# A change to a kernel

A Trainium2 kernel in raw Bass. Each change is traced through the code before it is run; then its result is given, and at the end why.

## The inputs

From the reference program:

~~~python
kernel_name = 'mk_cond_seq_d1_seqx_r4_e9ce3f'
~~~

The reference program's inputs, by name, type and shape:

~~~text
x: float32 [2, 1024, 288]
cond_1152: float32 [2, 288]
L0_cond_w_adaln: float32 [288, 1728]
L0_cond_b_adaln: float32 [1728]
L0_cond_w_qkv: float32 [288, 864]
L0_cond_b_qkv: float32 [864]
L0_cond_w_proj: float32 [288, 288]
L0_cond_b_proj: float32 [288]
L0_cond_w_gate: float32 [288, 4]
L0_cond_w1: float32 [4, 288, 1152]
L0_cond_b1: float32 [4, 1152]
L0_cond_w2: float32 [4, 1152, 288]
L0_cond_b2: float32 [4, 288]
~~~

## The kernel

This version passes the check below. Parts that the changes do not touch are left out, as marked.

~~~python
import math
from contextlib import ExitStack
import concourse.bass as bass
from concourse import mybir
ALU = mybir.AluOpType
ACT = mybir.ActivationFunctionType
AX = mybir.AxisListType
F32 = mybir.dt.float32
F32R = mybir.dt.float32r
F16 = mybir.dt.float16
I32 = mybir.dt.int32
U32 = mybir.dt.uint32
P = 128
B, N, C = 2, 1024, 288
T = B * N
NT = T // P
NH, HD = 16, 18
# ... lines 18 to 20 left out
NG = NH // GH
GG = B * NG
GC = GH * HD
HALF = N // 2
KT = N // P
QT = HALF // P
# ... lines 27 to 46 left out
def split_weights(eng, hi, lo, raw, done):
# ... lines 48 to 51 left out
    for i, q in enumerate((1, 3)):
        s = slice(q * HP, q * HP + REM)
# ... lines 54 to 61 left out
def rounds(*stages, extra=None):
    for r in range(min(0, *(d for d, _ in stages)), NT + max(d for d, _ in stages)):
# ... lines 64 to 68 left out
def build_kernel(nc, x, cond, w_adaln, b_adaln, w_qkv, b_qkv, w_proj, b_proj, w_gate, w1, b1, w2, b2, out):
    outer = ExitStack()
    def sb(stack, name, shape, dt=F32):
        return stack.enter_context(nc.sbuf_tensor(name, shape, dt))
    def far(stack, name, shape, dt=F32):
        return stack.enter_context(nc.sbuf_tensor(name, shape, dt, side="right"))
    def pb(stack, name, shape, dt=F32):
# ... lines 76 to 82 left out
    with outer:
# ... lines 84 to 99 left out
        with before_experts:
# ... lines 101 to 103 left out
            with setup_and_attention:
                v_aug = sb(setup_and_attention, "v_aug", [P, NT, NH, HA])
                wqk = (sb(setup_and_attention, "wqk_raw", [P, 3, 2, GC]),
                       sb(setup_and_attention, "wqk_hi", [P, 3, 2, GH, HP], F32R),
                       sb(setup_and_attention, "wqk_lo", [P, 2, 2, GH, HP], F32R),
                       sb(setup_and_attention, "bqk", [P, GG, 2]),
                       sem(setup_and_attention, "w_ld"), sem(setup_and_attention, "w_split"),
                       sem(setup_and_attention, "bias_ld"))
                heads = HeadParts(nc, sb, sem, setup_and_attention, x_hi, x_lo, wqk)
                late.stage_in(heads.parts)
                setup(nc, sb, pb, sem, xt, cond, w_adaln, b_adaln, w_qkv, b_qkv, x_hi, x_lo, mod_late, g_mlp, ident,
                      half_neg, v_aug, wqk, heads, outputs_in.tiles)
                late.projection_weights(far, before_experts)
                attention(nc, sb, pb, sem, w_qkv, ident, v_aug, wqk, heads, o_dram, late, outputs_in, mod_late)
# ... lines 118 to 137 left out
class LateWeights:
# ... lines 139 to 197 left out
    def store_expert_biases(self, eng):
        eng.wait_ge(self.tail_ld, 48)
        eng.wait_ge(self.eb_ok, 2)
        for e in range(NE):
            s = slice(e * HT, (e + 1) * HT)
# ... lines 203 to 207 left out
    def load_tail_chunk(self, eng, i):
        c = slice(i * C, (i + 1) * C)
# ... lines 210 to 220 left out
    def store_tail_chunk(self, eng, i):
        c = slice(i * C, (i + 1) * C)
# ... lines 223 to 256 left out
    def load_piece(self, eng, e, i):
# ... lines 258 to 261 left out
        if i < 3:
            c = slice(i * self.PIECE, (i + 1) * self.PIECE)
# ... lines 264 to 268 left out
        else:
            r = slice((i - 3) * self.PIECE, (i - 2) * self.PIECE)
            eng.dma_start(buf[:, :, 0:C], self.w2[e, r].rearrange("(k p) n -> p k n", p=P))\
               .then_inc(self.piece_ld[i % 2], 16)
    def piece(self, e, i):
        (w1s, w2s), raw = self.places[e], self.raw(e, i)
        if i < 3:
            c = slice(i * self.PIECE, (i + 1) * self.PIECE)
            hi, lo = (w[:, :, c] for w in w1s)
        else:
            r = slice(3 * (i - 3), 3 * (i - 2))
# ... lines 280 to 284 left out
    def piece_high(self, act, e, i):
        raw, hi, _ = self.piece(e, i)
# ... lines 287 to 293 left out
    def split_piece(self, pool, e, i):
        raw, hi, _ = self.piece(e, i)
# ... lines 296 to 306 left out
def split_group_weights(eng, wqk, g):
    wqk_raw, wqk_hi, wqk_lo, _, w_ld, w_split, _ = wqk
# ... lines 309 to 315 left out
    for i, q in enumerate((1, 3)):
        r = slice(q * HP, q * HP + REM)
# ... lines 318 to 320 left out
class HeadParts:
    Q_LO, Q_HI, K_HI, K_LO = range(4)
    BLOCK = 64
    MAX_ROW = 3 * HD
# ... lines 325 to 337 left out
    def ones_rows(self, pool, i):
        for hh in range(2):
            s = slice(hh * self.BLOCK + HP, (hh + 1) * self.BLOCK)
            pool.memset(f32(self.stacks[i][s, :, 1]), 1.0).then_inc(self.ones_ok, 1)
            pool.wait_ge(self.ones_ok, 2 * i + hh + 1)
    def products(self, g, a, half, bank, some=slice(0, len(PRODUCTS))):
# ... lines 344 to 366 left out
    def load_stack(self, eng, g, some=range(GH)):
        eng.wait_ge(self.parts_ok, self.parts_count(g, 3))
        eng.wait_ge(self.ones_ok, 2 * min(g + 1, self.STACKS))
        kinds = (slice(self.Q_HI, self.K_HI + 1), slice(self.Q_HI, self.K_LO + 1, 2), slice(self.Q_LO, self.K_HI + 1, 2))
        for h in some:
            for q, kind in enumerate(kinds):
                row = (h % 2) * self.BLOCK + q * HD
# ... lines 374 to 376 left out
def setup(nc, sb, pb, sem, xt, cond, w_adaln, b_adaln, w_qkv, b_qkv, x_hi, x_lo, mod_late, g_mlp, ident, half_neg, v_aug,
          wqk, heads, h):
# ... lines 379 to 381 left out
    with ctx:
# ... lines 383 to 436 left out
        def _(sp):
            for b in range(B):
                sp.dma_start(cond_t[:, :, b], cond[b].rearrange("(k p) -> p k", p=KC)).then_inc(cond_ld, 16)
            for part, cols in enumerate((slice(0, EARLY), slice(EARLY, MOD))):
# ... lines 441 to 457 left out
            heads.load_stack(sp, 0, (0, 1))
        @block.gpsimd
        def _(pool):
# ... lines 461 to 472 left out
            for i in range(2):
                heads.ones_rows(pool, i)
            def roots(b):
                s = slice(b * KT, (b + 1) * KT)
# ... lines 477 to 485 left out
            def first_group(r):
# ... lines 487 to 491 left out
                if r - 2 in UNITS_AT:
                    heads.low(pool, 0, UNITS_AT.index(r - 2))
            rounds((2, add_shift), extra=first_group)
        @block.scalar
        def _(act):
# ... lines 497 to 514 left out
            def first_group(r):
                if r - 1 in UNITS_AT:
# ... lines 517 to 519 left out
                    heads.high(act, 0, u, mod_ps[u % 2])
                    heads.whole(act, 0, u, mod_ps[u % 2])
            rounds((5, high_part), (3, remainder), (0, normalise), extra=first_group)
            heads.load_stack(act, 0, (2, 3))
        @block.vector
        def _(dve):
# ... lines 526 to 543 left out
            def variances(b):
                s = slice(b * KT, (b + 1) * KT)
                dve.wait_ge(mv_ok, (b + 1) * KT)
                nc.vector.tensor_scalar(veps[:, s], mv[:, s, 1], LN_EPS, None, ALU.add).then_inc(veps_ok, 1)
            def shifts(b):
                s = slice(b * KT, (b + 1) * KT)
# ... lines 550 to 570 left out
            def scale(t):
                dve.wait_ge(xn_ok, t + 1)
                if t >= 2:
                    dve.wait_ge(h_ok, t - 1)
                nc.vector.tensor_tensor(xm[:, t % 2], xn[:, t % 2], mod_early[:, t // KT, SC_MSA:SC_MSA + C],
                                        ALU.mult).then_inc(xm_ok, 1)
            def low_parts(t):
                s = slice(t * P, (t + 1) * P)
                dve.wait_ge(hi_ok, t + 1)
                nc.vector.tensor_tensor(x_lo[:, :, s], t_ps[t % 3][:, 0:2], f32(x_hi[:, 0:2, s]), ALU.subtract)
                nc.vector.tensor_tensor(x_hi[2 * HP:P, 2, s], t_ps[t % 3][2 * HP:P, 2], f32(x_hi[2 * HP:P, 2, s]),
                                        ALU.subtract).then_inc(lo_ok, 1)
            def values(t):
                dve.wait_ge(v_mm, t + 1)
                nc.vector.tensor_tensor(v_aug[:, t, :, 0:HD], v_ps[t % 2][:, 0:C].rearrange("p (h d) -> p h d", d=HD),
                                        bv[:].rearrange("p (h d) -> p h d", d=HD), ALU.add).then_inc(v_ok, 1)
            def beside(r):
                if 2 * B + r < len(MOD_BLOCKS):
                    modulation(2 * B + r)
                for i in (2 * r, 2 * r + 1):
                    if i < KT:
                        tile_stats(KT + i)
                    if 0 <= i - 2 < KT:
                        tile_moments(KT + i - 2)
                if r == 5:
                    variances(1)
                if r == 6:
                    shifts(1)
            rounds((12, values), (6, low_parts), (1, scale), extra=beside)
        @block.tensor
        def _(pe):
            def modulation(i):
                b, j = MOD_BLOCKS[i]
                if i in (0, 2 * B):
                    pe.wait_ge(wa_ld[i // (2 * B)], 32)
                if i >= 3:
                    pe.wait_ge(mod_ok, i - 2)
                for k in range(KN):
                    rows = slice(0, KC + (k == KN - 1))
                    mm = nc.tensor.matmul(mod_ps[i % 3][:, 0:C], silu_b[rows, k, b], wa[rows, k, j * C:(j + 1) * C],
                                          start=(k == 0), stop=(k == KN - 1))
                mm.then_inc(mod_mm, 1)
            pe.wait_ge(silu_ok, KN + 1)
            for i in range(2 * B):
                modulation(i)
            pe.wait_ge(const_ok, 3)
            pe.wait_ge(wv_ok, 4)
            def transposes(t):
                pe.wait_ge(rem_ok, t + 1)
                if t >= 3:
                    pe.wait_ge(lo_ok, t - 2)
                for k in range(3):
                    mm = nc.tensor.transpose(t_ps[t % 3][:, k], h[:, t % 4, k * P:(k + 1) * P], ident[:])
                mm.then_inc(t_ok, 1)
            def values(t):
                pe.wait_ge(lo_ok, t + 1)
                if t >= 2:
                    pe.wait_ge(v_ok, t - 1)
                for i, (xs, xk, ws, wk) in enumerate(PRODUCTS):
                    mm = nc.tensor.matmul(v_ps[t % 2][:, 0:C], (x_hi, x_lo)[xs][:, xk, t * P:(t + 1) * P],
                                          (wv_hi, wv_lo)[ws][:, wk], start=(i == 0), stop=(i == 6))
                mm.then_inc(v_mm, 1)
            def beside(r):
                if 2 * B + r < len(MOD_BLOCKS):
                    modulation(2 * B + r)
                if r in UNITS_AT:
                    u = UNITS_AT.index(r)
                    if u == 0:
                        pe.wait_ge(w_split, 4)
                        pe.wait_ge(mod_ok, len(MOD_BLOCKS))
                    if u >= 2:
                        pe.wait_ge(heads.proj_ok, u - 1)
                    pe.wait_ge(lo_ok, QT * (u // 2 + 1))
                    heads.multiply(0, u, mod_ps[u % 2])
            rounds((11, values), (4, transposes), extra=beside)
STEPS = 2 * KT
PAIRS = GH // 2
BLOCKS = 2 * GH * QT
PAIR_BLOCKS = 2
S_BANKS = 3
# ... lines 651 to 656 stand in the diff
    return UNITS + before + GH * st + h + sum(st > at for at in PROJ_AT if g + 2 < GG)
def proj_item(g, u):
    return u if g == 1 else score_item(g - 2, PROJ_AT[u], GH - 1) + 1
class MaxPlan:
    def __init__(self):
        self.lead, self.steps, self.last = [], [[] for _ in range(STEPS * GG)], []
        self.rows_at, self.out_at, self.count, self.block = {}, {}, 0, 0
        self.maxima(self.lead, BLOCKS)
        self.turn(self.lead, "rows", 0)
        self.maxima(self.lead, AHEAD)
        due = []
        for t, items in enumerate(self.steps):
            g, st = t // STEPS, t % STEPS
            begun = self.block // BLOCKS
            self.maxima(items, AHEAD + RATE * t + 2)
            for turn in due:
                self.turn(items, "rows", turn)
            if st == KT + 2:
                self.turn(items, "out", 2 * g)
            if st == 2 and g >= 1:
                self.turn(items, "out", 2 * g - 1)
# ... lines 678 to 683 stand in the diff
            if self.block + n > upto:
                break
            items.append((self.count, "max", self.block // BLOCKS, self.block % BLOCKS, n))
            self.block, self.count = self.block + n, self.count + 1
    def turn(self, items, kind, turn):
        (self.rows_at if kind == "rows" else self.out_at)[turn] = self.count
        items.append((self.count, kind, turn, 0, 0))
        self.count += 1
def attention(nc, sb, pb, sem, w_qkv, ident, v_aug, wqk, heads, o_dram, late, outputs_in, mod_late):
    ctx = ExitStack()
    with ctx:
        wqk_raw, _, _, _, w_ld, w_split, _ = wqk
        proj_mm, parts_ok, stack_ld = heads.proj_mm, heads.parts_ok, heads.stack_ld
        heads.stacks.append(sb(ctx, "stack2", [P, 2, 2, 2, HALF], F32R))
        stack = heads.stacks
        negmax = sb(ctx, "negmax", [P, 2, BLOCKS])
        rowmax = sb(ctx, "rowmax", [P, 2, GH * QT])
        rows_hi = sb(ctx, "rows_hi", [GH * QT, 2, P], F32R)
        rows_lo = sb(ctx, "rows_lo", [GH * QT, 2, P], F32R)
        probs = sb(ctx, "probs", [P, 2, GH, HALF])
        o_sb = sb(ctx, "o_sb", [P, 2, HALF])
        rsum = sb(ctx, "rsum", [P, 2, QT * GH])
        o_norm = sb(ctx, "o_norm", [P, 2, QT * GH, HD])
        late.tail_buffers(sb, ctx)
        s_ps = [pb(ctx, f"s_ps{i}", [P, HALF]) for i in range(S_BANKS)]
        m_ps = [pb(ctx, f"m_ps{i}", [P, 2, HALF]) for i in range(2)]
        o_ps = pb(ctx, "o_ps", [P, HALF])
        zero_ok = sem(ctx, "zero_ok")
        max_mm = sem(ctx, "max_mm")
        max_free = sem(ctx, "max_free")
        rowmax_ok = sem(ctx, "rowmax_ok")
        rows_step = sem(ctx, "rows_step")
        rows_ld = [[sem(ctx, f"rows_ld{i}_{j}") for j in range(PAIRS)] for i in range(2)]
        slot_mm = sem(ctx, "slot_mm")
        slot_free = sem(ctx, "slot_free")
        pv_free = sem(ctx, "pv_free")
        o_evac = sem(ctx, "o_evac")
        rsum_ok = sem(ctx, "rsum_ok")
        out_st = outputs_in.stored
        plan = MaxPlan()
        def max_bank(n):
            return m_ps[n % 2][:, 0]
        block = ctx.enter_context(nc.Block())
        @block.sync
        def _(sp):
            def load_w(g):
                if g < GG:
                    sp.wait_ge(w_split, 4 * g)
                    load_group_weights(sp, w_qkv, wqk_raw, w_ld, g)
            def load_stack(g):
                if g >= heads.STACKS:
                    sp.wait_ge(slot_mm, score_item(g - heads.STACKS, STEPS - 1, GH - 1) + 1)
                heads.load_stack(sp, g)
            def load_rows_of_max(g, half):
                sp.wait_ge(max_free, 2 + plan.rows_at[2 * g + half] + 1)
                for j in range(PAIRS):
                    for part, rows in enumerate((rows_hi, rows_lo)):
                        for hh in range(2):
                            row = hh * heads.BLOCK + heads.MAX_ROW + part
                            r = slice((hh * PAIRS + j) * QT, (hh * PAIRS + j + 1) * QT)
                            sp.dma_start(f32(stack[g % heads.STACKS][row:row + 1, j, 0, half])
                                         .rearrange("a (t n) -> a t n", t=QT),
                                         f32(rows[r, half]))\
                              .then_inc(rows_ld[half][j], 16)
            def store(g, half):
                sp.wait_ge(max_free, 2 + plan.out_at[2 * g + half] + 1)
                c = (g % NG) * GC
                sp.dma_start(o_dram[g // NG, half, :, :, c:c + GC],
                             o_norm[:, half].rearrange("p (t h) d -> p t (h d)", h=GH)).then_inc(out_st[half], 16)
            load_w(2)
            load_rows_of_max(0, 0)
            heads.load_stack(sp, 1, (2, 3))
            for g in range(GG):
                load_w(g + 3)
                if g >= 1:
                    store(g - 1, 1)
                load_rows_of_max(g, 1)
                if g == 1:
                    late.load_tails(sp)
                if g == 2:
# ... lines 764 to 768 left out
                if g == GG - 2:
                    for h in range(GH):
                        sp.wait_ge(stack_ld[h], 48 * GG)
# ... lines 772 to 774 left out
                if g == GG - 1:
# ... lines 776 to 778 left out
                if g + 1 < GG:
                    load_rows_of_max(g + 1, 0)
                if g + 2 < GG:
                    load_stack(g + 2)
                if g == GG - 2:
                    for i in (2, 3):
                        late.load_piece(sp, 0, i)
            for half in range(2):
                sp.wait_ge(out_st[half], 16 * (GG - 1))
            for t in range(outputs_in.BUFS):
                outputs_in.load(sp, t)
            store(GG - 1, 1)
        @block.gpsimd
        def _(pool):
            def split_w(g):
                if g < GG:
# ... lines 795 to 799 left out
            def parts(g, u):
                half, a = u // 2, u % 2
                hi, lo = ((heads.Q_HI, heads.Q_LO), (heads.K_HI, heads.K_LO))[a]
# ... lines 803 to 806 left out
                nc.gpsimd.tensor_copy(heads.parts[:, hi, half], heads.proj_f[:, u % 2]).then_inc(parts_ok, 1)
                pool.wait_ge(parts_ok, heads.parts_count(g, u) - 1)
                nc.gpsimd.tensor_tensor(heads.parts[:, lo, half], heads.proj_f[:, u % 2],
                                        f32(heads.parts[:, hi, half]), ALU.subtract).then_inc(parts_ok, 1)
            split_w(1)
            late.clear_bias_rows(nc.gpsimd)
            for g in range(1, GG):
# ... lines 814 to 816 left out
                if g == 1:
                    heads.ones_rows(pool, 2)
# ... lines 819 to 822 left out
            pool.wait_ge(slot_mm, proj_item(GG - 1, UNITS - 1) + 1)
# ... lines 824 to 827 left out
        def _(act):
            act.sem_inc(slot_free, S_BANKS)
            def project(g, u):
                k = proj_item(g, u)
                act.wait_ge(slot_mm, k + 1)
                act.wait_ge(parts_ok, heads.parts_count(g, u) - 4)
                nc.scalar.activation(heads.proj_f[:, u % 2], s_ps[k % S_BANKS][:], ACT.Identity,
                                     bias=wqk[3][:, g, u % 2:u % 2 + 1]).then_inc(slot_free, 1)
            def exponential(g, st, h):
                k = score_item(g, st, h)
                act.wait_ge(slot_mm, k + 1)
                if h == 0:
                    act.wait_ge(pv_free, 16 * g + st + 1)
                nc.scalar.activation(probs[:, st % 2, h], s_ps[k % S_BANKS][:], ACT.Exp, scale=SCALE)\
                  .then_inc(slot_free, 1)
            def out_of_bank(turn):
                act.wait_ge(pv_free, 2 + KT * (turn + 1))
                if turn >= 2:
                    act.wait_ge(max_mm, plan.out_at[turn - 2] + 1)
# ... lines 847 to 849 left out
            heads.load_stack(act, 1, (0, 1))
            for g in range(GG):
                for st in range(STEPS):
                    for h in range(GH):
                        exponential(g, st, h)
                    if st == 0 and g >= 1:
                        out_of_bank(2 * g - 1)
                    if st == KT:
                        out_of_bank(2 * g)
                    if st in PROJ_AT and g + 2 < GG:
                        project(g + 2, PROJ_AT.index(st))
            out_of_bank(2 * GG - 1)
        @block.vector
        def _(dve):
            nc.vector.memset(o_ps[:], 0.0).then_inc(zero_ok, 1)
            dve.sem_inc(max_free, 2)
            def maxima(n, turn, first, count):
                half = turn % 2
                dve.wait_ge(max_mm, n + 1)
                nc.vector.tensor_reduce(negmax[:, half, first:first + count], m_ps[n % 2][:], AX.X, ALU.max, negate=True)\
                  .then_inc(max_free, 1)
                if first + count == BLOCKS:
                    dve.wait_ge(max_free, 2 + n + 1)
# ... lines 873 to 875 left out
            def rows(n, turn):
# ... lines 877 to 884 left out
                nc.vector.tensor_tensor(rows_lo[:, half], bank[0:GH * QT, 0:P], f32(rows_hi[:, half]),
                                        ALU.subtract).then_inc(max_free, 1)
            def normalise(n, turn):
# ... lines 888 to 892 left out
                if g >= 1:
                    dve.wait_ge(out_st[half], 16 * g)
                nc.vector.tensor_tensor(o_norm[:, half], o[:, :, 0:HD],
                                        rsum[:, half].unsqueeze(2).broadcast_to([P, QT * GH, HD]),
                                        ALU.mult).then_inc(max_free, 1)
            def item(n, kind, turn, first, count):
                if kind == "max":
                    maxima(n, turn, first, count)
                elif kind == "rows":
                    rows(n, turn)
                else:
                    normalise(n, turn)
            for items in (plan.lead, *plan.steps, plan.last):
                for it in items:
                    item(*it)
        @block.tensor
        def _(pe):
            pe.sem_inc(pv_free, 2)
            def project(g, u, some):
                k = proj_item(g, u)
                if some.start == 0:
                    if u == 0:
                        pe.wait_ge(w_split, 4 * (g + 1))
                    pe.wait_ge(slot_free, k + 1)
                mm = heads.products(g, u % 2, u // 2, s_ps[k % S_BANKS][:], some)
                if some.stop == len(PRODUCTS):
                    mm.then_inc(slot_mm, 1)
            def maxima(n, turn, first, count):
                g, half = turn // 2, turn % 2
                s = g % heads.STACKS
                pe.wait_ge(max_free, n + 1)
                for i in range(count):
                    if half == 0 and (first + i) % (BLOCKS // PAIRS) == 0:
                        for hh in range(2):
                            pe.wait_ge(stack_ld[2 * ((first + i) // (BLOCKS // PAIRS)) + hh], 48 * (g + 1))
                    hh, kh, qt, j = ((first + i) % 2, (first + i) // 2 % 2, (first + i) // 4 % QT,
                                     (first + i) // (4 * QT))
                    r = slice(hh * heads.BLOCK, hh * heads.BLOCK + heads.MAX_ROW)
                    mm = nc.tensor.matmul(m_ps[n % 2][:, i], stack[s][r, j, 0, half, qt * P:(qt + 1) * P], stack[s][r, j, 1, kh],
                                          start=True, stop=True)
                mm.then_inc(max_mm, 1)
            def rows(n, turn):
                pe.wait_ge(max_free, n + 1)
                pe.wait_ge(rowmax_ok, turn + 1)
                nc.tensor.transpose(max_bank(n)[0:GH * QT, 0:P], rowmax[:, turn % 2], ident[:]).then_inc(max_mm, 1)
            def outputs(n, turn):
                pe.wait_ge(max_free, n + 1)
                pe.wait_ge(o_evac, turn + 1)
                for t in range(QT):
                    mm = nc.tensor.transpose(max_bank(n)[:, t * P:(t + 1) * P], o_sb[:, turn % 2, t * P:(t + 1) * P],
                                             ident[:])
                mm.then_inc(max_mm, 1)
            def item(n, kind, turn, first, count):
                if kind == "max":
                    maxima(n, turn, first, count)
                elif kind == "rows":
                    rows(n, turn)
                else:
                    outputs(n, turn)
            def scores(g, st, j):
                half, kt, s = st // KT, st % KT, g % heads.STACKS
                if kt == 0:
                    pe.wait_ge(rows_ld[half][j], 64 * (g + 1))
                for hh in range(2):
                    k = score_item(g, st, 2 * j + hh)
                    pe.wait_ge(slot_free, k + 1)
                    r = slice(hh * heads.BLOCK, hh * heads.BLOCK + heads.MAX_ROW + 2)
                    nc.tensor.matmul(s_ps[k % S_BANKS][:], stack[s][r, j, 1, kt // QT, (kt % QT) * P:(kt % QT + 1) * P],
                                     stack[s][r, j, 0, half], start=True, stop=True).then_inc(slot_mm, 1)
            def values(g, st):
                half, kt = st // KT, st % KT
                pe.wait_ge(slot_free, S_BANKS + score_item(g, st, GH - 1) + 1)
                if kt == 0:
                    n = 2 * g + half
                    if n == 0:
                        pe.wait_ge(zero_ok, 1)
                    else:
                        pe.wait_ge(o_evac, n)
                tile = (g // NG) * KT + kt
                for h in range(GH):
# ... lines 973 to 978 stand in the diff
                    unit, second = divmod(i - 3, 2)
                    project(1, unit, slice(4, len(PRODUCTS)) if second else slice(0, 4))
            for g in range(GG):
                for st in range(STEPS):
                    items = plan.steps[STEPS * g + st]
                    scores(g, st, 0)
                    for it in items[:1]:
                        item(*it)
                    if st >= 1:
                        values(g, st - 1)
                    elif g >= 1:
                        values(g - 1, STEPS - 1)
# ... lines 991 to 996 stand in the diff
                    for it in items[2:]:
# ... lines 998 to 1006 stand in the diff
    QUAD = P // HP
    PIECES_FROM = 11
    with ctx:
        o_in = outputs_in.tiles
        sb(ctx, "place1", [P, EXPERT_WORDS], F32R)
        late.w_raw = sb(ctx, "w_raw1", [P, 2, 3, late.PIECE])
        x_t = sb(ctx, "x2_t", [P, 2, QUAD, 3, P])
        gate_t = sb(ctx, "gate_t", [P, 2, P])
        x_in = sb(ctx, "xr", [P, DEEP, C])
        ot_hi = sb(ctx, "ot_hi", [P, 3, 3, P], F32R)
        ot_lo = sb(ctx, "ot_lo", [P, 3, 2, P], F32R)
        x1 = sb(ctx, "x1", [P, DEEP, C])
        stats = sb(ctx, "stats2", [P, 2, 6])
        mv = sb(ctx, "mv2", [P, 4, 2])
        veps = sb(ctx, "veps2", [P, NT])
        rstd = sb(ctx, "rstd2", [P, NT])
        xc = sb(ctx, "xc", [P, 3, C])
        xs = sb(ctx, "xs", [P, 3, C])
        h = sb(ctx, "h2", [P, 4, 3 * P])
        to_ps = [pb(ctx, f"to_ps{i}", [P, 3, P]) for i in range(3)]
        y_ps = [pb(ctx, f"y_ps{i}", [P, 512]) for i in range(2)]
        tx_ps = [pb(ctx, f"tx_ps{i}", [P, 3, P]) for i in range(2)]
        quad_ps, back_ps = gate_bank[:, 0:P], gate_bank[:, P:2 * P]
        xr_ld = [sem(ctx, f"xr_ld{i}") for i in range(DEEP)]
        xn_st = [sem(ctx, f"xn_st{i}") for i in range(4)]
        h_one = sem(ctx, "h_one")
        orem_ok = sem(ctx, "orem_ok")
        to_mm = sem(ctx, "to_mm")
        ohi_ok = sem(ctx, "ohi_ok")
        olo_ok = sem(ctx, "olo_ok")
        y_mm = sem(ctx, "y_mm")
        x1_ok = sem(ctx, "x1_ok")
        stat_ok = sem(ctx, "stat_ok2")
        mv_ok = sem(ctx, "mv_ok2")
        veps_ok = sem(ctx, "veps_ok2")
        rstd_ok = sem(ctx, "rstd_ok2")
        xc_ok = sem(ctx, "xc_ok")
        xs_ok = sem(ctx, "xs_ok")
        h_ok = sem(ctx, "h_ok2")
        rem_ok = sem(ctx, "rem_ok2")
        tx_mm = sem(ctx, "tx_mm")
        xt_ok = sem(ctx, "xt_ok2")
        quad_mm = sem(ctx, "quad_mm")
        quad_ok = sem(ctx, "quad_ok")
        block = ctx.enter_context(nc.Block())
        @block.sync
        def _(sp):
            def load(t):
                if t >= 4:
                    sp.wait_ge(to_mm, t - 3)
                    if t == KT:
                        for half in range(2):
                            sp.wait_ge(outputs_in.stored[half], 16 * GG)
                    outputs_in.load(sp, t)
            def load_x(t):
                if t >= DEEP:
                    sp.wait_ge(x1_ok, t - DEEP + 1)
                sp.dma_start(x_in[:, t % DEEP], xt[:, t]).then_inc(xr_ld[t % DEEP], 16)
            def store(t):
                sp.wait_ge(x1_ok, t + 1)
                sp.dma_start(ot[:, t], x1[:, t % DEEP]).then_inc(x1_st[t % DEEP], 16)
            def store_row(t):
                sp.wait_ge(rem_ok, t + 1)
                sp.dma_start(xn_dram[:, t], h[:, t % 4]).then_inc(xn_st[t % 4], 16)
            def piece(r):
                i, odd = divmod(r - PIECES_FROM, 2)
                if odd == 0 and 0 <= i < late.PIECES:
                    late.load_piece(sp, 1, i)
            rounds((13, store_row), (8, store), (2, load_x), (-2, load), extra=piece)
            for i in range(DEEP):
                sp.wait_ge(x1_st[i], 16 * len(range(i, NT, DEEP)))
            for i in range(4):
                sp.wait_ge(xn_st[i], 16 * NT // 4)
        @block.gpsimd
        def _(pool):
            nc.gpsimd.memset(h[:, :, C + 2 * REM:C + 2 * REM + 2], 1.0).then_inc(h_one, 1)
            nc.gpsimd.memset(h[:, :, C + 2 * REM + 2:3 * P], 0.0).then_inc(h_one, 1)
            def root(t):
                pool.wait_ge(veps_ok, t + 1)
                nc.gpsimd.tensor_tensor(rstd[:, t:t + 1], veps[:, t:t + 1], half_neg[:, t:t + 1], ALU.pow)\
# ... lines 1087 to 1100 left out
        def _(act):
# ... lines 1102 to 1135 left out
        def _(dve):
# ... lines 1137 to 1177 left out
        def _(pe):
# ... lines 1179 to 1227 left out
def mixture(nc, sb, pb, sem, out, xn_dram, g_mlp, ident, gate_bank, logits, late, weights, add_st):
# ... lines 1229 to 1236 left out
    with ctx:
# ... lines 1238 to 1251 left out
        with routing:
# ... lines 1253 to 1272 left out
            count = routing_buffer("r_count", [NE])
# ... lines 1274 to 1358 left out
        def _(sp):
# ... lines 1360 to 1366 left out
        def _(pool):
# ... lines 1368 to 1432 left out
        def _(act):
# ... lines 1434 to 1471 left out
        def _(dve):
# ... lines 1473 to 1476 left out
            for i in range(NE):
                for js, beat in ((slice(0, i), ALU.is_gt), (slice(i + 1, NE), ALU.is_ge)):
# ... lines 1479 to 1493 left out
            nc.vector.tensor_reduce(count[:], chosen[:], AX.X, ALU.add).then_inc(count_ok, 1)
# ... lines 1495 to 1604 left out
            def x_low(j):
                rem = slice(2 * HP, BIAS_AT)
# ... lines 1607 to 1610 left out
            def hidden_low(j):
                for c in range(UP):
                    s = slice(3 * c, 3 * (c + 1))
# ... lines 1614 to 1644 left out
        def _(pe):
# ... lines 1646 to 1648 left out
            nc.tensor.matmul(counts[:, 0:NE], before[:], count[:], start=True, stop=True)
            nc.tensor.matmul(counts[:, NE:2 * NE], ones[:], count[:], start=True, stop=True).then_inc(count_mm, 1)
# ... lines 1651 to 1734 left out
~~~

## The check

Each version is built for the chip and then run in the instruction-level simulator with its race detector on. The run must end, and the outputs must be finite and agree with the reference within bounds. A version can fail by a data race, a semaphore race, a deadlock, NaN or inf, wrong values, a read of memory that it has not written, or a refusal by the build. The simulator fills memory that was never written with NaN and refuses most reads of bytes that still belong to an earlier tile.

## Change 1, to the kernel above

~~~diff
--- before.py
+++ after.py
@@ -651,6 +651,7 @@
 AHEAD = 44
 RATE = 4
 PROJ_AT = (1, 4, 7, 10)
+WARM_FROM = 6
 UNITS = len(PROJ_AT)
 def score_item(g, st, h):
     before = sum(GH * STEPS + UNITS * (i + 2 < GG) for i in range(g))
@@ -678,6 +679,7 @@
             self.maxima(items, AHEAD + RATE * (t + 1))
             due = range(begun, self.block // BLOCKS)
         self.turn(self.last, "out", 2 * GG - 1)
+        self.last_max = max(it[0] for items in self.steps for it in items if it[1] == "max")
     def maxima(self, items, upto):
         while self.block < min(upto, 2 * GG * BLOCKS):
             n = PAIR_BLOCKS
@@ -973,6 +975,9 @@
                     mm = nc.tensor.matmul(o_ps[h * HP:h * HP + HA], v_aug[:, tile, (g % NG) * GH + h],
                                           probs[:, st % 2, h], start=(kt == 0), stop=(kt == KT - 1))
                 mm.then_inc(pv_free, 1)
+            def warm(i, count):
+                for _ in range(count):
+                    nc.tensor.matmul(m_ps[i][:, 1], stack[0][:, 0, 0, 0, 0:P], stack[0][:, 0, 1, 0], start=True, stop=True)
             for i, it in enumerate(plan.lead):
                 item(*it)
                 if 3 <= i < 3 + 2 * UNITS:
@@ -991,6 +996,9 @@
                     scores(g, st, 1)
                     for it in items[1:2]:
                         item(*it)
+                    if g == GG - 1 and st >= WARM_FROM:
+                        pe.wait_ge(max_free, 2 + plan.last_max + 1)
+                        warm(st % 2, 1)
                     unit = PROJ_AT.index(st) if st in PROJ_AT and g + 2 < GG else None
                     if unit is not None:
                         project(g + 2, unit, slice(0, 4))
@@ -998,9 +1006,12 @@
                         item(*it)
                     if unit is not None:
                         project(g + 2, unit, slice(4, len(PRODUCTS)))
+            warm(0, 4)
             values(GG - 1, STEPS - 1)
+            warm(1, 6)
             for it in plan.last:
                 item(*it)
+            warm(0, 8)
 def between(nc, sb, pb, sem, xt, ot, outputs_in, mod_late, ident, half_neg, xn_dram, gate_bank, logits, late, x1_st):
     ctx = ExitStack()
     DEEP = X1_BUFS
~~~

### Trace

1. The hunks in order:
   - A constant `WARM_FROM = 6`.
   - `self.last_max`, the largest item index of kind "max" in `plan.steps`.
   - `warm(i, count)`: matmuls into `m_ps[i][:, 1]`, stationary `stack[0][:, 0, 0, 0, 0:P]`, moving `stack[0][:, 0, 1, 0]`, no semaphore.
   - In the last group, from step 6, a PE wait on `max_free`, then one warm matmul into `m_ps[st % 2]`.
   - After the loops, 4, 6 and 8 more warm matmuls around the last `values` and `plan.last`.

2. Sizes: GH is 4 (heads loaded as (0,1) and (2,3), PAIRS 2), so NG = 4, GG = 8, QT = 4, BLOCKS = 32, STEPS = 16. Total blocks are 2·8·32 = 512. At t = 116 the second `maxima` call reaches 44 + 4·117 = 512, so the last max item lies at g = 7, st = 4. Rows turn 15 follows at st = 5, out 14 at st = 10, out 15 in `last`.

3. Can the new wait hang? Value 2 + last_max + 1 is reached when DVE frees item last_max, since `dve.sem_inc(max_free, 2)` seeds 2 and each visible item ending adds one. PE issued that item at st = 4, two steps before the first wait. Earlier DVE items need `out_st` counts: turn 13 needs 16·6 on half 1, whose sixth store SP issues as `store(5, 1)` at its g = 6. None of these needs PE work behind the new wait.

4. Does a warm write meet a DVE read? `m_ps` is [P, 2, HALF], 512 fp32 per half, hence one 2 KiB bank each. Max reads cover both banks, but all are freed by the wait. Rows and out items go through `max_bank`, `m_ps[n % 2][:, 0]`, the other bank. Three `s_ps`, four `m_ps` and one `o_ps` banks make eight. PE against itself is ordered here: its max items in these banks are behind the wait, and the warm matmuls all start at partition 0, one row tile, for which the Trainium skill, in its page on TensorE, says matmuls start and complete in program order. No collision here.

5. Are the stack bytes stable? Slot 0 serves groups 0, 3 and 6; group 7 uses slot 1. The last stack load into slot 0 is group 6. PE has passed `stack_ld` at 48·7 for heads 0 and 1, and `rows_ld[0][0]` at 64·7 in `scores(6, 0, 0)`. Later row loads for group 6 target half 1; the warm operands use half 0 and j = 0. Writers and reads are ordered.

6. Were all 128 partitions written? Existing matmuls slice each 64-row block to `heads.MAX_ROW` (54) or `heads.MAX_ROW + 2` (56) rows. The warm operands take `[:]`, partitions 0 to 127, in one contraction.
   - Moving side, index 1: `pool.memset(f32(self.stacks[i][s, :, 1]), 1.0)` fills rows 32..63 and 96..127, and loads fill rows 0..53 and 64..117. Complete.
   - Stationary side, index 0: `load_stack` writes three bands of 18, rows 0..53 and 64..117. `load_rows_of_max` writes row `hh * heads.BLOCK + heads.MAX_ROW + part`, giving 54, 55, 118 and 119. The ones memset touches only index 1. Rows 56..63 and 120..127 have no printed writer.

7. Could something else fill those rows? Parts of `HeadParts.__init__`, the `load_stack` body and the setup pool block are left out. The printed helpers confine every known write to 56 rows per block on side 0, and the passing matmuls stop exactly there. Nothing shown needs the other rows defined.

8. What follows at g = 7, st = 6: the first warm matmul reads 16 unwritten partitions of 128 columns, and the simulator holds NaN there. Each output contracts over all 128 rows, so multiplying by the ones does not cancel it. The result in `m_ps[0][:, 1]` is NaN. No later printed read uses that bank within attention, so the fault shows at the operand read rather than through the outputs.

9. Remaining place: the final 8 warm matmuls have no semaphore while the next block reuses SBUF. Whether the block end drains PE is not shown, and the Trainium skill does not say. Operand shape is legal: 128 stationary columns, 512 moving, both F32R, one bank out.

10. Weighing: the wait and bank choice close. The full-partition stationary read of rows 56..63 and 120..127 is certain on every schedule unless an unseen line clears side 0. The forecast is a read of never-written memory, with the NaN it produces in PSUM as its nearest alternative form.

Verdict before the run: it reads memory that it has not written, or goes out of bounds (chance of passing: 24 in 100).

### Result

The version read memory that it had not written, or went out of bounds.

~~~text
RuntimeError: Attempt to read data for sbuf tensor stack0 (id: 21) accessed memory that's partially uninitialized
~~~

## Trying a fix

Step 6 found this fault: the message's `stack0` is `stack[0]`, and its "partially uninitialized" part is side 0, rows 56..63 and 120..127, under the `[:` of `warm`. A repair must keep both operands inside written rows; the band `0:heads.MAX_ROW` that `maxima` contracts over does.

~~~diff
--- before.py
+++ after.py
@@ -978,5 +978,6 @@
             def warm(i, count):
                 for _ in range(count):
-                    nc.tensor.matmul(m_ps[i][:, 1], stack[0][:, 0, 0, 0, 0:P], stack[0][:, 0, 1, 0], start=True, stop=True)
+                    nc.tensor.matmul(m_ps[i][:, 1], stack[0][0:heads.MAX_ROW, 0, 0, 0, 0:P],
+                                     stack[0][0:heads.MAX_ROW, 0, 1, 0], start=True, stop=True)
             for i, it in enumerate(plan.lead):
                 item(*it)
~~~

Both operands now cover rows 0..53 of pair 0, the form `maxima` already reads in slot 0 after its `stack_ld` waits, and the last load there is group 6. Output, banks and waits are unchanged. The remaining risk is the last eight matmuls, which carry no semaphore: a block end that did not order them before reuse of `stack[0]` would show a race. `v_aug` crosses a block end without a printed wait on `v_ok`, which makes that unlikely. Chance of passing: 88 in 100.

The patched version passed the check.

The run confirms that rows 0..53 suffice and the check found no further fault; the patched version was not run on a chip. It cures the fault but gives up the 128-row contraction, leaving rows 54..127 unused; a side-0 memset beside the one in `ones_rows` could keep it, untried. The message names no side or rows. A wait on `v_ok` is printed, `pe.wait_ge(v_ok, t - 1)`, but it misses the last two tiles.

## Why change 1 failed

The rule that decides is the simulator's refusal of a read of unwritten memory, whether or not the result is used. Before the change, the row slices of `maxima` and `scores` kept the printed matmuls out of the gap. On a chip the bytes would be whatever lay there; the product goes to `m_ps[i][:, 1]`, which no printed line reads afterwards, so by the printed code only the checker objects (not run).

The trace in hindsight. The forecast was right, and step 6 decided it. Step 7 rested partly on left-out lines, the rest of `HeadParts` and the setup pool block; with side 1 covered by the printed memset and loads, the refusal shows that they did not fill the whole gap on side 0. In step 8 the NaN in `m_ps[0][:, 1]` is a consequence no run shows, since the read itself was refused. Step 9 left open the matmuls without a semaphore at the end; the patched version keeps `warm(0, 8)` and passes, which settles it for the simulator only.

To carry over. When a warm-up or dummy matmul borrows a buffer, compare its partition slice with the rows each side actually has written, and with the slices the real matmuls use, even if its result is thrown away.
